# A change to a kernel

A Trainium2 kernel in Tile for eight cores. Each change is traced through the code before it is run; then its result is given, and at the end why.

## The inputs

From the reference program:

~~~python
kernel_name = 'mk_cond_resid_d1_seqx_r4_8c6c49'
_drawn_inputs = setup_float32
def setup_float32(seed: int=0):
    np.random.seed(seed)
    _w = jnp.asarray
    def _rec_inputs():
        import jax
        import jax.numpy as jnp
        _rk = jax.random.key(0)
        x = -0.0002928 + 1 * jax.random.normal(jax.random.fold_in(_rk, 1), (64, 64, 256), jnp.float32)
        _lenS = 64 - jax.random.randint(jax.random.fold_in(_rk, 7), (64,), 0, max(1, 64 // 4) + 1, jnp.int32)
        _lenS2 = 64 - jax.random.randint(jax.random.fold_in(_rk, 8), (64,), 0, max(1, 64 // 4) + 1, jnp.int32)
        cond_256 = -0.106481 + 1.03144 * jax.random.normal(jax.random.fold_in(_rk, 11), (64, 64), jnp.float32)
        return (x, cond_256)
    x, cond_256 = _rec_inputs()
    def _L0_cond_setup():
        import jax, jax.numpy as jnp
        import numpy as np
        TOP_K = 2
        EPS = 1e-06
        B, S, H, G, E, M = (2, 512, 256, 64, 8, 512)
        key = jax.random.key(0)
        ks = jax.random.split(key, 16)
        s_h = 1.0 / np.sqrt(H)
        s_g = 1.0 / np.sqrt(G)
        s_m = 1.0 / np.sqrt(M)
        return {'x': jax.random.normal(ks[0], (B, S, H), jnp.float32), 'genre_embed': jax.random.normal(ks[1], (B, 1, G), jnp.float32), 'rms_w': jnp.ones((H,), jnp.float32), 'wg_W': jax.random.normal(ks[2], (H, E), jnp.float32) * s_h, 'wg_b': jnp.zeros((E,), jnp.float32), 'gg_W': jax.random.normal(ks[3], (G, E), jnp.float32) * s_g, 'gg_b': jnp.zeros((E,), jnp.float32), 'W1': jax.random.normal(ks[4], (E, H, M), jnp.float32) * s_h, 'b1': jnp.zeros((E, M), jnp.float32), 'W2': jax.random.normal(ks[5], (E, M, M), jnp.float32) * s_m, 'b2': jnp.zeros((E, M), jnp.float32), 'W3': jax.random.normal(ks[6], (E, M, H), jnp.float32) * s_m, 'b3': jnp.zeros((E, H), jnp.float32)}
    _L0_cond_all = _L0_cond_setup()
    _L0_cond_in = {k: v for k, v in _L0_cond_all.items() if k in ('rms_w', 'wg_W', 'wg_b', 'gg_W', 'gg_b', 'W1', 'b1', 'W2', 'b2', 'W3', 'b3')}
    del _L0_cond_all
    return {'x': x, 'cond_256': cond_256, 'L0_cond_rms_w': _L0_cond_in['rms_w'], 'L0_cond_wg_W': _L0_cond_in['wg_W'], 'L0_cond_wg_b': _L0_cond_in['wg_b'], 'L0_cond_gg_W': _L0_cond_in['gg_W'], 'L0_cond_gg_b': _L0_cond_in['gg_b'], 'L0_cond_W1': _L0_cond_in['W1'], 'L0_cond_b1': _L0_cond_in['b1'], 'L0_cond_W2': _L0_cond_in['W2'], 'L0_cond_b2': _L0_cond_in['b2'], 'L0_cond_W3': _L0_cond_in['W3'], 'L0_cond_b3': _L0_cond_in['b3']}
def setup_float32(seed=0):
    import zlib
    import numpy as np
    out = dict(_drawn_inputs(seed))
    spreads = {'L0_cond_rms_w': (1.0, 0.2),
     'L0_cond_wg_b': (0.0, 0.1),
     'L0_cond_gg_b': (0.0, 0.1),
     'L0_cond_b1': (0.0, 0.32),
     'L0_cond_b2': (0.0, 0.1),
     'L0_cond_b3': (0.0, 0.1)}
    factors = {}
    for name, (base, spread) in spreads.items():
        noise = np.random.default_rng([zlib.crc32(name.encode()), seed]).standard_normal(out[name].shape)
        drawn = base * np.exp(spread * noise) if base else spread * noise
        out[name] = jnp.asarray(drawn.astype(out[name].dtype))
    for name, factor in factors.items():
        out[name] = (out[name] * factor).astype(out[name].dtype)
    return out
def setup_inputs():
    return {k: jnp.asarray(v).astype(jnp.bfloat16) for k, v in setup_float32(0).items()}
~~~

## The kernel

This version passes the check below.

~~~python
from contextlib import ExitStack
from concourse import mybir
from concourse.masks import make_identity
from concourse.libnrt import (
    PhysicalAddress, get_dma_mask_from_physical, logical_to_physical_core_id)
BF = mybir.dt.bfloat16
F32 = mybir.dt.float32
I32 = mybir.dt.int32
U16 = mybir.dt.uint16
ALU = mybir.AluOpType
AF = mybir.ActivationFunctionType
AX = mybir.AxisListType
E, H, M, G = 8, 256, 512, 64
TT = 4
CAP = 64
GROUPS = [list(range(8))]
NF = 4
ALL, HA, HB = (0, 4), (0, 2), (2, 4)
PARTS = (HA, HB)
GRPS = [(p, ALL) for p in range(NF // 2)] + [(p, ts) for ts in PARTS for p in range(NF // 2, E // 2)]
UNITS = [(2 * p + i, ts) for p, ts in GRPS for i in range(2)]
NU = len(UNITS)
OVF_AT = 7
NW = NF + 2 * (E - NF)
RANKS = (0, 1, 4, 5, 2, 3, 6, 7)
RECV = {HA: ((0, 4), (4, 8)), HB: ((0, 2), (2, 4), (4, 8))}
def input_shard_spec():
    return {"x": (None, ("core_b", "core_a", "hbm"), None)}
def kernel(tc, ins, outs):
    nc = tc.nc
    out = outs[0]
    x = ins["x"]
    cond = ins["cond_256"]
    rms = ins["L0_cond_rms_w"]
    wgW, wgb = ins["L0_cond_wg_W"], ins["L0_cond_wg_b"]
    ggW, ggb = ins["L0_cond_gg_W"], ins["L0_cond_gg_b"]
    W1, b1 = ins["L0_cond_W1"], ins["L0_cond_b1"]
    W2, b2 = ins["L0_cond_W2"], ins["L0_cond_b2"]
    W3, b3 = ins["L0_cond_W3"], ins["L0_cond_b3"]
    with (
        tc.sbuf_pool(name="const", bufs=1) as cp,
        tc.sbuf_pool(name="work", bufs=2) as wp,
        tc.sbuf_pool(name="work2", bufs=2) as wp2,
        tc.sbuf_pool(name="work3", bufs=2) as wp3,
        tc.psum_pool(name="acc", bufs=1) as accp,
        tc.psum_pool(name="ps", bufs=6) as psp,
        nc.allow_non_contiguous_dma("small parameter loads"),
        ExitStack() as stack,
    ):
        ET = mybir.EngineType
        stack.enter_context(tc.manual_schedule(engines={ET.PE, ET.DVE, ET.Activation, ET.Pool}))
        x_sb = cp.tile([128, TT, H], BF, name="x_sb")
        nc.sync.dma_start(out=x_sb[:].rearrange("p t d -> p (t d)"), in_=x.rearrange("b (g t) d -> (b g) (t d)", g=2))
        ident = cp.tile([128, 128], BF, name="ident")
        make_identity(nc, ident[:])
        cond_sb = cp.tile([64, G], BF, name="cond_sb")
        gg_sb = cp.tile([G + 2, E], BF, name="gg_sb")
        wg_sb = cp.tile([128, 2, E], BF, name="wg_sb")
        rms_sb = cp.tile([128, 2], BF, name="rms_sb")
        prm = cp.tile([80, 128], BF, name="prm")
        b3_sb = cp.tile([E, H], BF, name="b3_sb")
        wrm = cp.tile([128, 2], F32, name="wrm")
        nc.vector.memset(wrm[:], 0.0)
        nc.scalar.activation(wrm[:, 1:2], wrm[:, 0:1], AF.Exp)
        w1 = [cp.tile([128, 2, M], BF, name=f"w1_{e}") for e in range(E)]
        w2 = [cp.tile([128, 4, M], BF, name=f"w2_{e}") for e in range(E)]
        w3 = [cp.tile([128, 4, H], BF, name=f"w3_{e}") for e in range(E)]
        def load_w(w, W, e):
            nc.sync.dma_start(out=w[e][:], in_=W[e].rearrange("(k p) m -> p k m", p=128))
        nc.sync.dma_start(out=wg_sb[:], in_=wgW.rearrange("(k p) e -> p k e", p=128))
        nc.gpsimd.dma_start(out=rms_sb[:], in_=rms.rearrange("(k p) -> p k", p=128))
        load_w(w1, W1, 0)
        nc.sync.dma_start(out=cond_sb[:], in_=cond[:, :])
        nc.gpsimd.dma_start(out=gg_sb[0:G, :], in_=ggW[:, :])
        nc.gpsimd.dma_start(out=gg_sb[G:G + 1, :], in_=wgb.rearrange("(o e) -> o e", o=1))
        nc.gpsimd.dma_start(out=gg_sb[G + 1:G + 2, :], in_=ggb.rearrange("(o e) -> o e", o=1))
        load_w(w1, W1, 1)
        nc.sync.dma_start(out=prm[0:32, :], in_=b1.rearrange("e (t p) -> (e t) p", p=128))
        nc.sync.dma_start(out=prm[32:64, :], in_=b2.rearrange("e (t p) -> (e t) p", p=128))
        load_w(w2, W2, 0)
        nc.sync.dma_start(out=prm[64:80, :], in_=b3.rearrange("e (t p) -> (e t) p", p=128))
        nc.gpsimd.dma_start(out=b3_sb[:], in_=b3[:, :])
        for i in range(2, E + 2):
            if i < E:
                load_w(w1, W1, i)
            load_w(w3, W3, i - 2)
            if i <= E:
                load_w(w2, W2, i - 1)
        engs = {"pe": nc.tensor, "act": nc.scalar, "dve": nc.vector}
        creg, nreg, wreg = {}, {}, {}
        def const_regs(nm):
            for v, r in creg[nm].items():
                engs[nm].reg_mov(r, v)
        for nm, eng in engs.items():
            creg[nm] = {v: eng.alloc_register(f"{nm}_c{v}") for v in (1, 128, CAP, TT, 2)}
            if nm != "pe":
                const_regs(nm)
            wreg[nm] = [eng.alloc_register(f"{nm}_w{i}") for i in range(4)]
            nreg[nm] = eng.alloc_register(f"{nm}_n")
        wid = cp.tile([1, 12], F32, name="wid")
        widc = cp.tile([1, 12], F32, name="widc")
        nc.gpsimd.memset(wid[:], 1.0)
        ones = cp.tile([128, 128], BF, name="ones")
        nc.vector.memset(ones[:], 1.0)
        mhalf = cp.tile([128, TT], F32, name="mhalf")
        nc.vector.memset(mhalf[:], -0.5)
        cT = cp.tile([G + 2, 64, 2], BF, name="cT")
        nc.vector.memset(cT[G:G + 2], 1.0)
        yT = []
        for i in range(2):
            yT.append([])
            for hh in range(2):
                t = cp.tile([128, TT, 128], BF, name=f"yT{i}{hh}")
                nc.vector.memset(t[:], 0.0)
                yT[i].append(t)
        tri = cp.tile([128, 128], BF, name="tri")
        nc.gpsimd.affine_select(
            out=tri[:], in_=ones[:], compare_op=ALU.is_gt, fill=0.0, base=0,
            pattern=[[1, 128]], channel_multiplier=-1,
        )
        io_i = cp.tile([128, CAP], I32, name="io_i")
        nc.gpsimd.iota(io_i[:], pattern=[[1, CAP]], base=1, channel_multiplier=0)
        def warm(n):
            wt = psp.tile([128, 512], F32, name="wt", tag="ps")
            for i in range(n):
                nc.tensor.matmul(wt[:, 0:128], lhsT=ident[:], rhs=ident[:], start=True, stop=True)
        acc = [accp.tile([128, 2, H], F32, name=f"acc{i}") for i in range(2)]
        def resid(b):
            nc.tensor.matmul(acc[b][:], lhsT=ident[:], rhs=x_sb[:, b:4:2, :],
                             start=True, stop=False, skip_group_check=True)
        ss = cp.tile([128, TT], F32, name="ss")
        junk = [cp.tile([128, H], F32, name=f"junk{t}") for t in range(TT)]
        def square_act(t):
            nc.scalar.activation(junk[t][:], x_sb[:, t, :], AF.Square, accum_out=ss[:, t:t + 1])
        def square_dve(t):
            nc.vector.scalar_tensor_tensor(
                junk[t][:], x_sb[:, t, :], 1.0, x_sb[:, t, :], op0=ALU.mult, op1=ALU.mult, accum_out=ss[:, t:t + 1])
        cT_ps = psp.tile([64, 64], BF, name="cT_ps", tag="ps")
        xT_ps = [psp.tile([128, 2, 128], BF, name=f"xT_ps{t}", tag="ps") for t in range(TT)]
        xT = [cp.tile([128, 2, 128], BF, name=f"xT{t}") for t in range(TT)]
        order = (0, 1, 3, 2)
        for t in order:
            for k in range(2):
                nc.tensor.transpose(xT_ps[t][:, k, :], x_sb[:, t, k * 128:(k + 1) * 128], ident[:])
        nc.tensor.transpose(cT_ps[:], cond_sb[:], ident[0:64, 0:64])
        wf = cp.tile([128, 2, E], F32, name="wf")
        whl = cp.tile([128, 2, 2, E], BF, name="whl")
        rstd = cp.tile([128, TT], F32, name="rstd")
        ms = cp.tile([128, TT], F32, name="ms")
        square_act(0)
        square_act(2)
        square_dve(1)
        square_dve(3)
        nc.vector.tensor_scalar(ms[:], ss[:], 1e-6 * H, None, op0=ALU.add)
        nc.gpsimd.tensor_tensor(rstd[:], ms[:], mhalf[:], op=ALU.pow)
        nc.scalar.copy(xT[0][:], xT_ps[0][:])
        nc.vector.tensor_copy(xT[1][:], xT_ps[1][:])
        nc.scalar.copy(xT[3][:], xT_ps[3][:])
        nc.vector.tensor_tensor(wf[:], wg_sb[:], rms_sb[:].unsqueeze(2).to_broadcast([128, 2, E]), op=ALU.mult)
        nc.vector.tensor_copy(xT[2][:], xT_ps[2][:])
        nc.vector.tensor_copy(whl[:, :, 0, :], wf[:])
        nc.vector.tensor_tensor(whl[:, :, 1, :], wf[:], whl[:, :, 0, :], op=ALU.subtract)
        nc.vector.tensor_copy(cT[0:G], cT_ps[:].unsqueeze(2).to_broadcast([64, 64, 2]))
        io64 = cp.tile([128, CAP], BF, name="io64")
        nc.vector.tensor_copy(io64[:], io_i[:])
        io8 = cp.tile([128, E], F32, name="io8")
        nc.vector.tensor_scalar(io8[:], io_i[:, 0:E], -1.0, None, op0=ALU.add)
        lg_ps = psp.tile([128, TT, E], F32, name="lg_ps", tag="ps")
        for t in order:
            for i, (hl, k) in enumerate(((0, 0), (0, 1), (1, 0), (1, 1))):
                nc.tensor.matmul(lg_ps[:, t, :], lhsT=xT[t][:, k, :], rhs=whl[:, k, hl, :],
                                 start=(i == 0), stop=(i == 3))
        gl_ps = psp.tile([128, E], F32, name="gl_ps", tag="ps")
        nc.tensor.matmul(gl_ps[:], lhsT=cT[:].rearrange("g a b -> g (a b)"), rhs=gg_sb[:], start=True, stop=True)
        gl = cp.tile([128, E], F32, name="gl")
        nc.scalar.copy(gl[:], gl_ps[:])
        resid(0)
        resid(1)
        warm(8)
        lgs = cp.tile([128, TT, E], F32, name="lgs")
        logit = cp.tile([128, TT, E], F32, name="logit")
        m8 = cp.tile([128, TT, 8], F32, name="m8")
        idx = cp.tile([128, TT, 8], U16, name="idx")
        nc.vector.scalar_tensor_tensor(lgs[:], lg_ps[:], H ** 0.5, rstd[:].unsqueeze(2).to_broadcast([128, TT, E]),
                                       op0=ALU.mult, op1=ALU.mult)
        nc.vector.tensor_tensor(logit[:], lgs[:], gl[:].unsqueeze(1).to_broadcast([128, TT, E]), op=ALU.add)
        for t in range(TT):
            nc.vector.max(m8[:, t, :], logit[:, t, :])
        for t in range(TT):
            nc.vector.max_index(idx[:, t, :], m8[:, t, :], logit[:, t, :])
        dl = cp.tile([128, TT, E], F32, name="dl")
        nc.gpsimd.tensor_tensor(dl[:], logit[:], m8[:, :, 0:1].to_broadcast([128, TT, E]), op=ALU.subtract)
        ex = cp.tile([128, TT, E], F32, name="ex")
        nc.scalar.activation(ex[:], dl[:], AF.Exp)
        eq = cp.tile([128, 2, TT, E], BF, name="eq")
        nc.vector.tensor_tensor(
            eq[:], idx[:, :, 0:2].rearrange("p t j -> p j t").unsqueeze(3).to_broadcast([128, 2, TT, E]),
            io8[:].unsqueeze(1).unsqueeze(1).to_broadcast([128, 2, TT, E]), op=ALU.is_equal)
        mask = cp.tile([128, TT, E], BF, name="mask")
        nc.vector.tensor_tensor(mask[:], eq[:, 0], eq[:, 1], op=ALU.add)
        const_regs("pe")
        cum_ps = psp.tile([128, TT * E], F32, name="cum_ps", tag="ps")
        cnt_ps = psp.tile([1, TT, E], F32, name="cnt_ps", tag="ps")
        for j in range(2):
            nc.tensor.matmul(cnt_ps[:].rearrange("p t e -> p (t e)"), lhsT=ones[:, 0:1],
                             rhs=eq[:, j].rearrange("p t e -> p (t e)"), start=(j == 0), stop=(j == 1))
        for j in range(2):
            nc.tensor.matmul(cum_ps[:], lhsT=tri[:], rhs=eq[:, j].rearrange("p t e -> p (t e)"),
                             start=(j == 0), stop=(j == 1))
        prm_ps = psp.tile([128, 80], BF, name="prm_ps", tag="ps")
        nc.tensor.transpose(prm_ps[:], prm[:], ident[0:80, 0:80])
        warm(7)
        mflat = mask[:].rearrange("p t e -> p (t e)")
        valm = cp.tile([128, TT, E], BF, name="valm")
        words = [cp.tile([1, 4], F32, name="words0"), cp.tile([1, 4], I32, name="words1")]
        nc.vector.tensor_reduce(wid[:, 0:NF], cnt_ps[:].rearrange("p t e -> p e t")[:, 0:NF, :], axis=AX.X, op=ALU.max)
        nc.vector.tensor_reduce(wid[:, NF:NW].rearrange("p (h e) -> p h e", h=2),
                                cnt_ps[:].rearrange("p (h t) e -> p h e t", h=2)[:, :, NF:E, :], axis=AX.X, op=ALU.max)
        nc.vector.scalar_tensor_tensor(
            valm[:].rearrange("p t e -> p (t e)"), cum_ps[:], 1.0, mflat, op0=ALU.add, op1=ALU.mult)
        most = cp.tile([1, 1], I32, name="most")
        nc.vector.tensor_scalar(widc[:], wid[:], float(CAP), 1.0, op0=ALU.min, op1=ALU.max)
        def build_P(P, p, t0, t1):
            n = t1 - t0
            nc.vector.tensor_tensor(
                P[:, t0:t1], valm[:, t0:t1, 2 * p:2 * p + 2].unsqueeze(3).to_broadcast([128, n, 2, CAP]),
                io64[:].unsqueeze(1).unsqueeze(1).to_broadcast([128, n, 2, CAP]), op=ALU.is_equal)
        def build_Pw(p, P):
            Pw = wp.tile([128, TT, 2, CAP], BF, name="Pw")
            nc.gpsimd.tensor_tensor(
                Pw[:], P[:], cw[:, :, 2 * p:2 * p + 2].unsqueeze(3).to_broadcast([128, TT, 2, CAP]), op=ALU.mult)
            return Pw
        P0 = wp.tile([128, TT, 2, CAP], BF, name="P")
        def build_P0(e, t0, t1):
            n = t1 - t0
            nc.vector.tensor_tensor(
                P0[:, t0:t1, e, :], valm[:, t0:t1, e:e + 1].to_broadcast([128, n, CAP]),
                io64[:].unsqueeze(1).to_broadcast([128, n, CAP]), op=ALU.is_equal)
        build_P0(0, 0, TT)
        nc.vector.scalar_tensor_tensor(words[0][:], widc[:, 4:8], 256.0, widc[:, 0:4], op0=ALU.mult, op1=ALU.add)
        build_P0(1, 0, 2)
        nc.vector.scalar_tensor_tensor(words[1][:], widc[:, 8:12], 65536.0, words[0][:], op0=ALU.mult, op1=ALU.add)
        build_P0(1, 2, TT)
        nc.vector.tensor_reduce(most[:], wid[:], axis=AX.X, op=ALU.max)
        xg0 = [wp.tile([128, TT, 128], BF, name=f"xg{k}_4") for k in range(2)]
        bias = cp.tile([128, 80], F32, name="bias")
        nc.scalar.copy(bias[:], prm_ps[:])
        for e in range(2):
            for k in range(2):
                d_ps = psp.tile([128, TT, CAP], F32, name="d_ps0", tag="ps")
                for t in range(TT):
                    nc.tensor.matmul(d_ps[:, t, :], lhsT=x_sb[:, t, k * 128:(k + 1) * 128],
                                     rhs=P0[:, t, e, :], start=True, stop=True)
                (nc.scalar.copy if k == 0 else nc.vector.tensor_copy)(xg0[k][:, :, e * CAP:(e + 1) * CAP], d_ps[:])
        warm(3)
        P1 = wp.tile([128, TT, 2, CAP], BF, name="P")
        build_P(P1, 1, 0, 2)
        def load_widths():
            for nm, eng in engs.items():
                eng.reg_load(wreg[nm], words[1][0:1, 0:4])
        def shapes(nm, eng, u):
            return eng.shape_register(2 * (u % 8)), eng.shape_register(2 * (u % 8) + 1)
        def set_width(u):
            t0, t1 = UNITS[u][1]
            for nm, eng in engs.items():
                c = creg[nm]
                nv = nreg[nm]
                w = UNITS[u][0] + (E - NF if t0 == 2 else 0)
                eng.reg_alu(nv, wreg[nm][w % 4], 8 * (w // 4), ALU.logical_shift_right)
                eng.reg_alu(nv, nv, 255, ALU.bitwise_and)
                eng.move_shape(list(shapes(nm, eng, u)),
                               [[(c[1], nv), (c[128], c[t1 - t0]), (c[1], c[1]), (c[1], c[1])],
                                [(c[1], nv), (c[CAP], c[t1 - t0]), (c[1], c[1]), (c[1], c[1])]])
        def evac(on_act, o, osh, i, bcol, u, relu):
            eng = nc.scalar if on_act else nc.vector
            sh = shapes(None, eng, u)
            o, i = o.shape_from_register(sh[osh]), i.shape_from_register(sh[1])
            if on_act:
                nc.scalar.activation(o, i, AF.Relu if relu else AF.Identity, bias=bcol)
            elif relu:
                nc.vector.tensor_scalar(o, i, bcol, 0.0, op0=ALU.add, op1=ALU.max)
            else:
                nc.vector.tensor_scalar(o, i, bcol, None, op0=ALU.add)
        pools = [wp]
        xgs, Pws, h1s, h2s, PTs, yss = {}, {}, {}, {}, {}, {}
        def sel(p, half):
            if half == 0:
                P = pools[0].tile([128, TT, 2, CAP], BF, name="P")
                build_P(P, p, 0, 2)
                Pws[p] = P
            else:
                P = Pws[p]
                build_P(P, p, 2, 4)
                Pws[p] = (P, build_Pw(p, P))
        def disp(p, ts):
            P = Pws[p][0]
            n = ts[1] - ts[0]
            xg = []
            for k in range(2):
                d_ps = psp.tile([128, n, 128], F32, name="d_ps", tag="ps")
                for t in range(*ts):
                    nc.tensor.matmul(d_ps[:, t - ts[0], :], lhsT=x_sb[:, t, k * 128:(k + 1) * 128],
                                     rhs=P[:, t, :, :].rearrange("p e c -> p (e c)"), start=True, stop=True)
                g = pools[0].tile([128, n, 128], BF, name=f"xg{k}_{n}")
                (nc.vector.tensor_copy if k == 0 else nc.scalar.copy)(g[:], d_ps[:])
                xg.append(g[:])
            for q, sub in GRPS:
                if q == p and ts[0] <= sub[0] and sub[1] <= ts[1]:
                    xgs[q, sub] = [g[:, sub[0] - ts[0]:sub[1] - ts[0], :] for g in xg]
        def l1(u):
            e, ts = UNITS[u]
            n, sh = ts[1] - ts[0], shapes(None, nc.tensor, u)
            xg, e2 = xgs[e // 2, ts], e % 2
            h1s[u] = []
            hps = [psp.tile([128, n, CAP], F32, name="hp", tag="ps") for mt in range(4)] if u == 0 else [None] * 4
            def mm(mt, k):
                nc.tensor.matmul(hps[mt][:].shape_from_register(sh[1]), lhsT=w1[e][:, k, mt * 128:(mt + 1) * 128],
                                 rhs=xg[k][:, :, e2 * CAP:(e2 + 1) * CAP].shape_from_register(sh[0]),
                                 start=(k == 0), stop=(k == 1))
            if u == 0:
                for mt in range(4):
                    mm(mt, 0)
            for mt in range(4):
                if u:
                    hps[mt] = psp.tile([128, n, CAP], F32, name="hp", tag="ps")
                    mm(mt, 0)
                mm(mt, 1)
                hp = hps[mt]
                h1 = pools[0].tile([128, n, CAP], BF, name=f"h1_{mt}_{n}")
                evac(mt % 2 == 0 or (mt == 1 and u < 2), h1[:], 1, hp[:], bias[:, e * 4 + mt:e * 4 + mt + 1], u, True)
                h1s[u].append(h1)
        def l2(u):
            e, ts = UNITS[u]
            n, sh = ts[1] - ts[0], shapes(None, nc.tensor, u)
            h1 = h1s[u]
            h2s[u] = []
            for mt in range(4):
                hp = psp.tile([128, n, CAP], F32, name="hp", tag="ps")
                for k in range(4):
                    nc.tensor.matmul(hp[:].shape_from_register(sh[1]), lhsT=w2[e][:, k, mt * 128:(mt + 1) * 128],
                                     rhs=h1[k][:].shape_from_register(sh[1]), start=(k == 0), stop=(k == 3))
                h2 = pools[0].tile([128, n, CAP], BF, name=f"h2_{mt}_{n}")
                evac(mt % 2 == 0, h2[:], 1, hp[:], bias[:, 32 + e * 4 + mt:32 + e * 4 + mt + 1], u, True)
                h2s[u].append(h2)
        def l3(u):
            e, ts = UNITS[u]
            n, sh = ts[1] - ts[0], shapes(None, nc.tensor, u)
            h2, p, e2 = h2s[u], e // 2, e % 2
            for hh in range(2):
                yp = psp.tile([128, n, CAP], F32, name="hp", tag="ps")
                for k in range(4):
                    nc.tensor.matmul(yp[:].shape_from_register(sh[1]), lhsT=w3[e][:, k, hh * 128:(hh + 1) * 128],
                                     rhs=h2[k][:].shape_from_register(sh[1]), start=(k == 0), stop=(k == 3))
                evac(hh == 0, yT[p % 2][hh][:, ts[0]:ts[1], e2 * CAP:(e2 + 1) * CAP], 0, yp[:],
                     bias[:, 64 + e * 2 + hh:64 + e * 2 + hh + 1], u, False)
        def pwt(p, ts):
            Pw = Pws[p][1]
            n = ts[1] - ts[0]
            pt_ps = psp.tile([128, n, 128], BF, name="pt_ps", tag="ps")
            for t in range(*ts):
                nc.tensor.transpose(pt_ps[:, t - ts[0], :], Pw[:, t].rearrange("p e c -> p (e c)"), ident[:])
            PT = pools[0].tile([128, n, 128], BF, name=f"PT{n}")
            nc.scalar.copy(PT[:], pt_ps[:])
            PTs[p, ts] = PT
        def by_half(p, ts):
            return p == NP - 1 and ts == HB
        def yst(p, ts):
            n = ts[1] - ts[0]
            ys = []
            for i in range(2):
                if by_half(p, ts):
                    ws = [(t, i) for t in range(n)]
                else:
                    ws = [(t, hh) for t in range(n) for hh in range(2)][i * n:(i + 1) * n]
                ys_ps = psp.tile([128, n * 128], BF, name="ys_ps", tag="ps")
                for j, (t, hh) in enumerate(ws):
                    nc.tensor.transpose(ys_ps[:, j * 128:(j + 1) * 128], yT[p % 2][hh][:, ts[0] + t, :], ident[:])
                y = pools[0].tile([128, n * 128], BF, name=f"ys{i}_{n}")
                (nc.vector.tensor_copy if (i == 0) != by_half(p, ts) else nc.scalar.copy)(y[:], ys_ps[:])
                ys.append(y)
            yss[p, ts] = ys
        def comb(p, ts):
            n = ts[1] - ts[0]
            if by_half(p, ts):
                for i in range(2):
                    for t in range(*ts):
                        nc.tensor.matmul(acc[t % 2][:, t // 2, i * 128:(i + 1) * 128], lhsT=PTs[p, ts][:, t - ts[0], :],
                                         rhs=yss[p, ts][i][:, (t - ts[0]) * 128:(t - ts[0] + 1) * 128],
                                         start=False, stop=True, skip_group_check=True)
                return
            w = min(n * 128, H)
            for j in range(n * H // w):
                t, c = ts[0] + j * w // H, j * w % H
                y = yss[p, ts][j * w // (n * 128)]
                nc.tensor.matmul(acc[t % 2][:, t // 2, c:c + w], lhsT=PTs[p, ts][:, t - ts[0], :],
                                 rhs=y[:, j * w % (n * 128):j * w % (n * 128) + w],
                                 start=False, stop=(p == NP - 1), skip_group_check=True)
        def overflow():
            cwo = cp.tile([128, TT, E], F32, name="cwo")
            nc.vector.scalar_tensor_tensor(cwo[:], valm[:], float(CAP), cw[:], op0=ALU.is_gt, op1=ALU.mult)
            cwob = cp.tile([128, TT, E], BF, name="cwob")
            nc.vector.tensor_copy(cwob[:], cwo[:])
            ct_ps = psp.tile([E, TT, 128], BF, name="ct_ps", tag="ps")
            for t in range(TT):
                nc.tensor.transpose(ct_ps[:, t, :], cwob[:, t, :], ident[:])
            ct = cp.tile([E, TT, 128], BF, name="ct")
            nc.vector.tensor_copy(ct[:], ct_ps[:])
            def add(t, lhsT, rhs):
                nc.tensor.matmul(acc[t % 2][:, t // 2, :], lhsT=lhsT, rhs=rhs, start=False, stop=False,
                                 skip_group_check=True)
            def relu(h, hp, bcol, mt):
                if mt % 2:
                    nc.vector.tensor_scalar(h[:], hp[:], bcol, 0.0, op0=ALU.add, op1=ALU.max)
                else:
                    nc.scalar.activation(h[:], hp[:], AF.Relu, bias=bcol)
            for t in range(TT):
                add(t, ct[:, t, :], b3_sb[:])
            for e in range(E):
                ho = [[], []]
                for mt in range(4):
                    hp = psp.tile([128, TT, 128], F32, name="ohp", tag="ps")
                    for t in range(TT):
                        for k in range(2):
                            nc.tensor.matmul(hp[:, t, :], lhsT=w1[e][:, k, mt * 128:(mt + 1) * 128],
                                             rhs=xT[t][:, k, :], start=(k == 0), stop=(k == 1))
                    h = pools[0].tile([128, TT, 128], BF, name=f"oh1_{mt}")
                    relu(h, hp, bias[:, e * 4 + mt:e * 4 + mt + 1], mt)
                    ho[0].append(h)
                for mt in range(4):
                    hp = psp.tile([128, TT, 128], F32, name="ohp", tag="ps")
                    for k in range(4):
                        nc.tensor.matmul(hp[:], lhsT=w2[e][:, k, mt * 128:(mt + 1) * 128], rhs=ho[0][k][:],
                                         start=(k == 0), stop=(k == 3))
                    h = pools[0].tile([128, TT, 128], BF, name=f"oh2_{mt}")
                    relu(h, hp, bias[:, 32 + e * 4 + mt:32 + e * 4 + mt + 1], mt)
                    ho[1].append(h)
                for t in range(TT):
                    yp = psp.tile([128, H], F32, name="oyp", tag="ps")
                    for k in range(4):
                        nc.tensor.matmul(yp[:], lhsT=ho[1][k][:, t, :], rhs=w3[e][:, k, :],
                                         start=(k == 0), stop=(k == 3))
                    y = pools[0].tile([128, H], BF, name=f"oy{t}")
                    nc.vector.tensor_scalar(y[:], yp[:], cwo[:, t, e:e + 1], None, op0=ALU.mult)
                    add(t, ident[:], y[:])
        NP = E // 2
        every = {}
        def result(ts):
            t0, t1 = ts
            ob = every[ts][0][:, 0, :]
            for t in range(*ts):
                (nc.scalar.copy if t % 2 else nc.vector.tensor_copy)(
                    ob[:, (t - t0) * H:(t - t0 + 1) * H], acc[t % 2][:, t // 2, :])
            i = sum(len(RECV[q]) for q in PARTS[:PARTS.index(ts)])
            o = out.rearrange("b (r g t) d -> g b r t d", r=8, g=2)
            for arm in tc.SwitchCoreId([ET.Pool, ET.SP]):
                rank = arm.logical % 8
                peers = [logical_to_physical_core_id(arm.logical - rank + r, arm.node_id_4) for r in range(8)]
                masks = [get_dma_mask_from_physical(peers[r], peers[0]) for r in range(8)]
                if rank:
                    slab = RANKS.index(rank)
                    k = [slab < r1 for r0, r1 in RECV[ts]].index(True)
                    dst = PhysicalAddress.from_phys(peers[0], node_id=arm.node_id_4)
                    cc.remote_dma(every[ts][k][:, slab - RECV[ts][k][0], :], ob, remote_sem=cc.sems[i + k],
                                  pid=dst.pnc, routing_id=dst.rid, dma_engine_mask=masks[rank])
                    continue
                if i == 0:
                    cc.wait_entry_barrier(synchronizes=[])
                for k, (r0, r1) in enumerate(RECV[ts]):
                    ev = every[ts][k]
                    cc.wait_inc(cc.sems[i + k], sum(bin(m).count("1") for m in [masks[r] for r in RANKS[max(r0, 1):r1]]),
                                acquire=[shared(ts, k)])
                    for g in range(2):
                        (nc.gpsimd if ts == HB and k == 1 and g == 1 else nc.sync).dma_start(out=o[g][:, r0:r1, t0:t1, :].rearrange("b r t d -> b r (t d)"),
                                          in_=ev[:].rearrange("(b g) r f -> g b r f", g=2)[g])
        def shared(ts, k):
            return every[ts][k][:, 1:, :] if k == 0 else every[ts][k][:]
        for ts in PARTS:
            every[ts] = [cp.tile([128, r1 - r0, (ts[1] - ts[0]) * H], BF, name=f"every{ts[0]}_{r0}")
                         for r0, r1 in RECV[ts]]
        def group(u):
            return GRPS[u // 2]
        if True:
            load_widths()
            xgs[group(0)] = [xg0[0][:], xg0[1][:]]
            cc = stack.enter_context(tc.collective(
                replica_groups=GROUPS, shared_outs=[shared(ts, k) for ts in PARTS for k in range(len(RECV[ts]))],
                sems=sum(len(r) for r in RECV.values())))
            set_width(0)
            l1(0)
            build_P(P1, 1, 2, 4)
            sm = cp.tile([128, TT], F32, name="sm")
            nc.vector.tensor_reduce(sm[:], ex[:], axis=AX.X, op=ALU.add)
            rs = cp.tile([128, TT], F32, name="rs")
            nc.vector.reciprocal(rs[:], sm[:])
            cwu = cp.tile([128, TT, E], F32, name="cwu")
            nc.gpsimd.tensor_tensor(cwu[:], ex[:], mask[:], op=ALU.mult)
            cw = cp.tile([128, TT, E], BF, name="cw")
            nc.gpsimd.tensor_tensor(cw[:], cwu[:], rs[:].unsqueeze(2).to_broadcast([128, TT, E]), op=ALU.mult)
            Pws[0] = (P0, build_Pw(0, P0))
            Pws[1] = (P1, build_Pw(1, P1))
            set_width(1)
            sel_at = {}
            for p in range(2, NP):
                sel_at[2 * p - 5] = [(p, 0)]
                sel_at[2 * p - 4] = [(p, 1)]
            def step(u):
                if u + 2 < NU and u:
                    l1(u + 2)
                if u + 3 < NU:
                    if (u + 3) % 2 == 0 and u > 0:
                        p, ts = group(u + 3)
                        if (p, ts) not in xgs:
                            disp(p, ts if ts == ALL or ts == HA else HB)
                    set_width(u + 3)
                if u > 0 and u % 2 == 0:
                    yst(*group(u - 1))
                if u >= 0:
                    l3(u)
                if u == 0:
                    l1(u + 2)
                if u >= 0 and u % 2 == 0:
                    pwt(*group(u))
                fin = u > 0 and u % 2 == 0 and group(u - 1)[0] == NP - 1
                if fin:
                    comb(*group(u - 1))
                    result(group(u - 1)[1])
                if u + 1 < NU:
                    l2(u + 1)
                if u == -1:
                    disp(*group(2))
                for a in sel_at.get(u, ()):
                    sel(*a)
                if u > 0 and u % 2 == 0 and not fin:
                    comb(*group(u - 1))
            def tail():
                cc.rebase()
                for u in range(OVF_AT + 1, NU):
                    step(u)
                yst(*group(NU - 1))
                comb(*group(NU - 1))
                result(PARTS[-1])
            for u in range(-1, OVF_AT + 1):
                step(u)
                if u == 1:
                    cmax = nc.values_load(most[0:1, 0:1], engines=(ET.PE, ET.DVE, ET.Activation, ET.Pool, ET.SP), min_val=0, max_val=128,
                                  skip_runtime_bounds_check_because="a count among 128 tokens")
            state = [dict(d) for d in (xgs, Pws, h1s, h2s, PTs, yss)]
            with tc.If(cmax > CAP, preferred_fallthrough_block=False) as most_if:
                pools[0] = wp2
                overflow()
                tail()
            pools[0] = wp3
            for d, old in zip((xgs, Pws, h1s, h2s, PTs, yss), state):
                d.clear()
                d.update(old)
            with most_if.Else():
                tail()
~~~

## The check

Each version is built for the chip and then run in the instruction-level simulator with its race detector on. The run must end, and the outputs must be finite and agree with the reference within bounds. A version can fail by a data race, a semaphore race, a deadlock, NaN or inf, wrong values, a read of memory that it has not written, or a refusal by the build. The simulator fills memory that was never written with NaN and refuses most reads of bytes that still belong to an earlier tile. Tile gives a tile its slot at its first write; tiles of one tag take their slots in the order in which the code first writes them, while other ready work may be reordered; a deadlock over slots is found when the kernel is built. The race detector takes semaphore waits and drains, with what follows from them, as order. Queue order serves between TensorE's matmuls and transposes, except in the row-tile case below; on another engine it does not order a compute instruction's write after an earlier compute instruction's read, whatever the distance. It also counts as data races, when nothing orders them, two engines on one PSUM bank and 32-partition quadrant, reads included; two matmuls from different row tiles of one tiling mode into one bank and quadrant; and two Pool instructions in which different Q7 cores both read or both write the same 16 partitions, the cores being counted from each operand's start partition. A wait on an engine's compute instruction covers its earlier compute instructions. Most reads of SBUF or PSUM bytes last written under another tensor's name are refused, padding included.

## Change 1, to the kernel above

~~~diff
--- before.py
+++ after.py
@@ -237,9 +237,9 @@
                 P0[:, t0:t1, e, :], valm[:, t0:t1, e:e + 1].to_broadcast([128, n, CAP]),
                 io64[:].unsqueeze(1).to_broadcast([128, n, CAP]), op=ALU.is_equal)
         build_P0(0, 0, TT)
-        nc.vector.scalar_tensor_tensor(words[0][:], widc[:, 4:8], 256.0, widc[:, 0:4], op0=ALU.mult, op1=ALU.add)
+        nc.gpsimd.scalar_tensor_tensor(words[0][:], widc[:, 4:8], 256.0, widc[:, 0:4], op0=ALU.mult, op1=ALU.add)
         build_P0(1, 0, 2)
-        nc.vector.scalar_tensor_tensor(words[1][:], widc[:, 8:12], 65536.0, words[0][:], op0=ALU.mult, op1=ALU.add)
+        nc.gpsimd.scalar_tensor_tensor(words[1][:], widc[:, 8:12], 65536.0, words[0][:], op0=ALU.mult, op1=ALU.add)
         build_P0(1, 2, TT)
         nc.vector.tensor_reduce(most[:], wid[:], axis=AX.X, op=ALU.max)
         xg0 = [wp.tile([128, TT, 128], BF, name=f"xg{k}_4") for k in range(2)]
~~~

### Trace

1. The diff, in order.
   - Hunk line 1: `words[0]` (F32, [1, 4], partition 0) is now computed by `nc.gpsimd.scalar_tensor_tensor` from `widc[:, 4:8]` and `widc[:, 0:4]`.
   - Hunk line 2: `words[1]` (I32, [1, 4]) is now computed by the same Pool instruction from `widc[:, 8:12]` and `words[0][:]`.
   - No tag, PSUM bank, shape or index changes. Only the queue changes, from Vector to Pool.

2. Does either instruction touch PSUM, which Pool cannot reach? `wid = cp.tile([1, 12], F32, ...)`, `widc` and `words` all come from SBUF: `cp` is `tc.sbuf_pool(name="const", bufs=1)`. The PSUM reads of `cnt_ps` stay in the two `nc.vector.tensor_reduce` calls. The memory is legal.

3. Who writes the operands before Pool reads them? `nc.vector.tensor_scalar(widc[:], wid[:], float(CAP), 1.0, op0=ALU.min, op1=ALU.max)` fills all 12 columns, and it comes earlier in the code. Of `wid`, columns 0:4 come from the first reduce and 4:12 from the second (NW = 4 + 8 = 12). Pool's read of `widc` is now cross-engine. `widc` is an ordinary tile, so Tile records a read-after-write and emits a semaphore wait on the Vector write.

4. Is the second Pool instruction ordered after the first? It reads `words[0]`, which the first writes. Both start at partition 0 with one partition, so core 0 alone owns those bytes; the stale-data case of different Q7 cores, which the Trainium skill describes for GPSIMD dispatch, does not arise. The dependency through `words[0]` is also visible to Tile.

5. Are the Pool neighbours harmful? Before the pair on Pool stands `nc.gpsimd.tensor_tensor(dl[:], logit[:], ...)`; after it come `cwu`, `cw` and `build_Pw`. None writes `widc` or `words`. `dl` runs on all cores but writes other bytes. Neither `widc` nor `words` is rewritten later, so no write-after-read arises.

6. Can the consumers run early? `eng.reg_load(wreg[nm], words[1][0:1, 0:4])` runs on PE, Activation and Vector. Each reads a tile whose writer is now Pool, so each gets a wait on Pool. On Vector this load formerly followed its own engine's write; now it crosses engines, and the tracked dependency supplies the wait.

7. Does a cycle form under `manual_schedule`? Pool's pair needs `widc` from Vector, and earlier Pool work needs only `logit` and `m8`, also already issued. Vector then runs `build_P0`, `most`, the `xg0` copies and `build_P(P1, 1, 0, 2)`; none needs `words`. The loads wait on Pool, and Pool's next compute item, `cwu`, needs `ex` and `mask`, which precede the loads. `cw` needs `rs`, issued on Vector after the loads, but the pair stands ahead of `cw` on Pool. No cycle.

8. Are the values still exact? First trip: widths of 1 give 1·256 + 1 = 257, then 65536 + 257 = 65793. The last, at the cap: 64·256 + 64 = 16448, then 64·65536 + 16448 = 4210752. This is below 2^24 = 16777216, so fp32 arithmetic is exact and conversion to I32 has no fraction to round. `set_width` then shifts by 0, 8 or 16 and masks with 255, recovering 1..64.

9. Is the instruction accepted on Pool? The passing code issues `tensor_tensor`, `memset`, `iota` and `affine_select` on Pool, but `scalar_tensor_tensor` only on Vector. The Trainium skill's GPSIMD reference describes elementwise `tensor_tensor` there, and its Vector page names `scalar_tensor_tensor` among instructions whose SBUF start partitions the back end compares. Here all start at partition 0. The Trainium skill does not say whether Pool has the opcode. No printed line decides it, so a build refusal stays a residual risk and not a finding.

10. Weighing. Ordering, memory, range and queue progress all hold. The riskiest new access is the register load of `words[1]` now written by Pool; the tile dependency on `words[1]` closes it. The one fault that could come first is the build refusing this instruction on Pool, which nothing printed establishes. The forecast is a pass, with that reservation.

Verdict before the run: it passes the check (chance of passing: 56 in 100).

### Result

The version was refused by the build.

~~~text
ValueError: I-351: Engine Pool is invalid for TensorScalarPtr instruction. Must be DVE. A scalar_tensor_tensor runs only on the Vector engine (DVE), and the compiler refuses the program. Use nc.vector.scalar_tensor_tensor
~~~

## Trying a fix

The message says that `scalar_tensor_tensor`, built as a TensorScalarPtr instruction, runs only on DVE and is invalid on Pool. Both changed lines, for `words[0]` and `words[1]`, issue `nc.gpsimd.scalar_tensor_tensor`, so each is refused; no run was reached. Trace step 9 left this open as a residual risk. The other printed `scalar_tensor_tensor` calls are on Vector. The repair has to pack the widths on Pool without that instruction. `memset` and `tensor_tensor` already build there. A tile holding 256.0 in columns 0:4 and 65536.0 in columns 4:8 scales `widc[:, 4:12]` in one multiply, and two adds then form `words[0]` and `words[1]`. Constants in a tile avoid relying on `tensor_scalar`, which no printed line issues on Pool.

~~~diff
--- before.py
+++ after.py
@@ -101,4 +101,8 @@
         widc = cp.tile([1, 12], F32, name="widc")
         nc.gpsimd.memset(wid[:], 1.0)
+        wmul = cp.tile([1, 8], F32, name="wmul")
+        nc.gpsimd.memset(wmul[:, 0:4], 256.0)
+        nc.gpsimd.memset(wmul[:, 4:8], 65536.0)
+        wscaled = cp.tile([1, 8], F32, name="wscaled")
         ones = cp.tile([128, 128], BF, name="ones")
         nc.vector.memset(ones[:], 1.0)
@@ -238,7 +242,8 @@
                 io64[:].unsqueeze(1).to_broadcast([128, n, CAP]), op=ALU.is_equal)
         build_P0(0, 0, TT)
-        nc.gpsimd.scalar_tensor_tensor(words[0][:], widc[:, 4:8], 256.0, widc[:, 0:4], op0=ALU.mult, op1=ALU.add)
+        nc.gpsimd.tensor_tensor(wscaled[:], widc[:, 4:12], wmul[:], op=ALU.mult)
+        nc.gpsimd.tensor_tensor(words[0][:], wscaled[:, 0:4], widc[:, 0:4], op=ALU.add)
         build_P0(1, 0, 2)
-        nc.gpsimd.scalar_tensor_tensor(words[1][:], widc[:, 8:12], 65536.0, words[0][:], op0=ALU.mult, op1=ALU.add)
+        nc.gpsimd.tensor_tensor(words[1][:], wscaled[:, 4:8], words[0][:], op=ALU.add)
         build_P0(1, 2, TT)
         nc.vector.tensor_reduce(most[:], wid[:], axis=AX.X, op=ALU.max)
~~~

Every new Pool instruction is a `memset` or `tensor_tensor`, so the refusal should go. All operands lie on partition 0, and Tile orders them through `widc`, `wmul`, `wscaled` and `words`. The two tiles add 64 bytes of data per partition. The largest sum stays 4210752, below 2^24. The remaining risk is the F32 to I32 output of the last add on Pool, which the passing code never exercised; a pass is likely. Chance of passing: 88 in 100.

The patched version was refused by the build.

~~~text
AssertionError: tensor_tensor on nc.gpsimd: an integer add needs in0, in1 and out of one dtype, got dt.float32, dt.float32 and dt.int32 (neuron-cc: NCC_EBIR028 "Integer TensorTensor operation add requires matching dtypes for all operands"); convert first, or use nc.vector.tensor_tensor
~~~

### A second try, on top of the first

The first cause was right: the refusal of `scalar_tensor_tensor` is gone. The first patch fell short, because its last add brought in a second refusal. The message gives that call's dtypes: `wscaled[:, 4:8]` and `words[0][:]` are both float32, while `words[1]` is created as I32, and this add, with its integer output, needs one dtype throughout on Pool. The add into `words[0]` is F32 in all three operands and keeps that rule. The repair has to keep the sum in F32 and convert it in a separate instruction. A new F32 tile takes the sum, and a Pool `tensor_copy` writes it to `words[1]`, which stays I32 for `reg_load`. Converting `widc` before the arithmetic would need more integer tiles and an integer multiply. The other printed Pool `tensor_tensor` calls have no integer operand.

~~~diff
--- before.py
+++ after.py
@@ -245,5 +245,7 @@
         nc.gpsimd.tensor_tensor(words[0][:], wscaled[:, 0:4], widc[:, 0:4], op=ALU.add)
         build_P0(1, 0, 2)
-        nc.gpsimd.tensor_tensor(words[1][:], wscaled[:, 4:8], words[0][:], op=ALU.add)
+        wsum = cp.tile([1, 4], F32, name="wsum")
+        nc.gpsimd.tensor_tensor(wsum[:], wscaled[:, 4:8], words[0][:], op=ALU.add)
+        nc.gpsimd.tensor_copy(words[1][:], wsum[:])
         build_P0(1, 2, TT)
         nc.vector.tensor_reduce(most[:], wid[:], axis=AX.X, op=ALU.max)
~~~

The add now has three F32 operands, and the conversion stands in its own Pool copy. `wsum` adds 16 bytes of data on partition 0. Whole numbers up to 4210752 convert exactly, and Tile orders the copy after the add and the three `reg_load` calls after the copy. The remaining risk is a refusal of the F32 to I32 copy on Pool, as no printed line casts there by `tensor_copy`; it weighs little. Chance of passing: 90 in 100.

The patched version passed the check.

The run confirms that the widths can be packed on Pool with `tensor_tensor`, `memset` and a converting `tensor_copy`; the patched version was not run on a chip. The patch cures the fault for the check and keeps the whole change. It gives up the fused form: two instructions become four, with two `memset` calls and three small tiles besides. The conversion alone could also go on `nc.vector`, which would hand back part of the change; no run tried that.

## Why change 1 failed

The refusal turns on the engine alone: the build takes this instruction on Vector only, and the rule comes from its message. Before the change both lines were on `nc.vector`, and that choice protected them. The second run adds a rule for Pool: an integer add by `tensor_tensor` takes both inputs and the output in one dtype, so a float32 sum needs its conversion to int32 as a separate instruction.

On a chip. The build refuses this version, so no program exists and nothing reaches a chip.

The trace in hindsight. Step 9 went wrong. It saw that the passing code issues `scalar_tensor_tensor` "only on Vector", then filed a build refusal as "a residual risk and not a finding", and step 10 forecast a pass on that. That Pool accepts the instruction was assumed without a check. The printed code gave a hint: Pool's elementwise arithmetic is all `tensor_tensor` (`rstd`, `dl`, `Pw`, `cwu`, `cw`). A hint is not the rule, which the message supplies.

Step 7 is loose in one place: earlier Pool work does not need only `logit` and `m8`, since `rstd` reads `ms` and `mhalf`, and `tri` reads `ones`. These too are written earlier on Vector, so its finding of no cycle stands.

The sums of step 8 recount correctly and stay below 16777216. The trace's ordering findings were not tested on the changed lines themselves, as the build stopped first. The patched version, which also packs the widths on Pool from `widc` and feeds the same register loads, passed with the race detector on.

To carry over. When a change moves a `scalar_tensor_tensor` from `nc.vector` to `nc.gpsimd`, settle first whether that engine takes the instruction at all: the build allows it only on Vector, even where `tensor_tensor` on Pool is accepted. When it is rewritten as `tensor_tensor` on Pool, check the dtypes too: an add with an int32 output needs both inputs and the output in one dtype, and a float32 sum that must end as an integer needs a separate conversion, of the inputs before the add or of the sum after it.
